# Halo row moves for the vector-engine convolution channels shifted from the scalar engine to the vector engine, with a semaphore of their own

A Trainium2 kernel in raw Bass, reviewed for correctness before it was run.

## The reference

~~~python
import numpy as np
import jax
import jax.numpy as jnp
def _softmax(x, axis=-1):
    return jax.nn.softmax(x, axis=axis)
def _gelu(x):
    return jax.nn.gelu(x, approximate=True)
def _silu(x):
    return jax.nn.silu(x)
def _sigmoid(x):
    return jax.nn.sigmoid(x)
def _layernorm(x, axis=-1, eps=1e-5):
    m = jnp.mean(x, axis=axis, keepdims=True)
    v = jnp.var(x, axis=axis, keepdims=True)
    return (x - m) / jnp.sqrt(v + eps)
def _scatter_add(tgt, idx, src, axis=0):
    return tgt.at[idx].add(src)
def _segment_sum(src, seg, n):
    return jax.ops.segment_sum(src, seg, n)
kernel_name = 'mk_conv_preact_d2_conv_nhwc192_845b2f'
def setup_inputs(seed: int = 0):
    np.random.seed(seed)
    _w = jnp.asarray
    def _rec_inputs():
        import jax
        import jax.numpy as jnp
        _gk = jax.random.key(seed)
        x = -0.0002221 + 1 * jax.random.normal(jax.random.fold_in(_gk, 1), (8, 128, 128, 192), jnp.float32)
        return x
    x = _rec_inputs()
    def _L0_conv_setup():
        import jax, jax.numpy as jnp
        import numpy as np
        from jax import lax
        B, H, W, C = (8, 128, 128, 192)
        NUM_HEADS = 4
        EPS = 1e-12
        def _l2_normalize(x, axis=-1):
            sq = jnp.sum(x * x, axis=axis, keepdims=True)
            return x * lax.rsqrt(jnp.maximum(sq, EPS))
        key = jax.random.key(seed)
        k1, k2, k3, k4 = jax.random.split(key, 4)
        x = jax.random.normal(k1, (B, H, W, C), dtype=jnp.float32)
        qkv_w = jax.random.normal(k2, (C, 3 * C), dtype=jnp.float32) * 0.05
        dw_w = jax.random.normal(k3, (3, 3, 1, 3 * C), dtype=jnp.float32) * 0.05
        proj_w = jax.random.normal(k4, (C, C), dtype=jnp.float32) * 0.05
        temperature = jnp.ones((NUM_HEADS, 1, 1), dtype=jnp.float32)
        return {'x': x, 'qkv_w': qkv_w, 'dw_w': dw_w, 'proj_w': proj_w, 'temperature': temperature}
    _L0_conv_all = _L0_conv_setup()
    _L0_conv_in = {k: v for k, v in _L0_conv_all.items() if k in ('qkv_w', 'dw_w', 'proj_w', 'temperature', )}
    del _L0_conv_all
    def _L1_conv_setup():
        import jax, jax.numpy as jnp
        import numpy as np
        G = 16
        K = 3
        key = jax.random.key(seed)
        feature = jax.random.normal(key, (2, 128, 192, 192), dtype=jnp.float32)
        return {'feature': feature}
    _L1_conv_all = _L1_conv_setup()
    _L1_conv_in = {k: v for k, v in _L1_conv_all.items() if k in ()}
    del _L1_conv_all
    return {
        "x": x,
        "L0_conv_qkv_w": _L0_conv_in["qkv_w"],
        "L0_conv_dw_w": _L0_conv_in["dw_w"],
        "L0_conv_proj_w": _L0_conv_in["proj_w"],
        "L0_conv_temperature": _L0_conv_in["temperature"],
    }
def reference(x, L0_conv_qkv_w, L0_conv_dw_w, L0_conv_proj_w, L0_conv_temperature):
    import jax
    import jax.numpy as jnp
    def _L0_conv_ref(x, qkv_w, dw_w, proj_w, temperature):
        import jax, jax.numpy as jnp
        import numpy as np
        from jax import lax
        B, H, W, C = (8, 128, 128, 192)
        NUM_HEADS = 4
        EPS = 1e-12
        def _l2_normalize(x, axis=-1):
            sq = jnp.sum(x * x, axis=axis, keepdims=True)
            return x * lax.rsqrt(jnp.maximum(sq, EPS))
        b, h, w, c = x.shape
        heads = NUM_HEADS
        c_head = c // heads
        hw = h * w
        qkv = jnp.einsum('bhwc,cd->bhwd', x, qkv_w)
        qkv = lax.conv_general_dilated(qkv, dw_w, window_strides=(1, 1), padding='SAME', dimension_numbers=('NHWC', 'HWIO', 'NHWC'), feature_group_count=3 * c)
        q, k, v = jnp.split(qkv, 3, axis=-1)
        q = q.reshape(b, heads, c_head, hw)
        k = k.reshape(b, heads, c_head, hw)
        v = v.reshape(b, heads, c_head, hw)
        q = _l2_normalize(q, axis=-1)
        k = _l2_normalize(k, axis=-1)
        attn = jnp.einsum('bncs,bnds->bncd', q, k)
        attn = attn * temperature[None]
        attn = jax.nn.softmax(attn, axis=-1)
        out = jnp.einsum('bncd,bnds->bncs', attn, v)
        out = out.reshape(b, h, w, c)
        out = jnp.einsum('bhwc,cd->bhwd', out, proj_w)
        return out
    def _L1_conv_ref(feature):
        import jax, jax.numpy as jnp
        import numpy as np
        G = 16
        K = 3
        B, C, H, W = feature.shape
        Cg = C // G
        Hm, Wm = (H - K + 1, W - K + 1)
        L = Hm * Wm
        slices = [feature[:, :, ki:ki + Hm, kj:kj + Wm] for ki in range(K) for kj in range(K)]
        patches = jnp.stack(slices, axis=2)
        motif = patches.reshape(B, G, Cg * 9, L).reshape(B, G, 9, Cg, L)
        gram = jnp.einsum('bgjcl,bgjdl->bgjcd', motif, motif)
        sq = jnp.einsum('bgjcl,bgjcl->bgjc', motif, motif)
        d2 = sq[..., :, None] + sq[..., None, :] - 2.0 * gram
        eye = jnp.eye(Cg, dtype=bool)
        d2 = jnp.where(eye, jnp.inf, d2)
        nn_idx = jnp.argmin(d2, axis=-1)
        u_max = jnp.max(nn_idx, axis=-1)
        c_max = jnp.sum(nn_idx == u_max[..., None], axis=-1).astype(feature.dtype)
        motif_nn = jnp.take_along_axis(motif, u_max[..., None, None], axis=3)
        term = jnp.floor(motif * motif_nn * c_max[..., None, None] / Cg)
        batch_mask = (jnp.arange(B) != 0).astype(feature.dtype).reshape(B, 1, 1, 1, 1)
        out_ser = motif * batch_mask + term
        ser2 = out_ser.reshape(B, G, 9 * Cg, L).reshape(B, G, Cg, 9, Hm, Wm)
        out = jnp.zeros((B, G, Cg, H, W), feature.dtype)
        for k in range(K * K):
            ki, kj = (k // K, k % K)
            out = out.at[:, :, :, ki:ki + Hm, kj:kj + Wm].add(ser2[:, :, :, k])
        return out.reshape(B, C, H, W)
    def _gn(v, G=32, eps=1e-5):
        B_, H_, W_, C_ = v.shape
        g = v.reshape(B_, H_, W_, G, C_ // G)
        m = jnp.mean(g, axis=(1, 2, 4), keepdims=True)
        s = jnp.var(g, axis=(1, 2, 4), keepdims=True)
        return ((g - m) / jnp.sqrt(s + eps)).reshape(v.shape)
    def _ln_c(v, eps=1e-6):
        m = jnp.mean(v, axis=-1, keepdims=True)
        s = jnp.var(v, axis=-1, keepdims=True)
        return (v - m) / jnp.sqrt(s + eps)
    def _ln_t(v, eps=1e-5):
        m = jnp.mean(v, axis=-1, keepdims=True)
        s = jnp.var(v, axis=-1, keepdims=True)
        return (v - m) / jnp.sqrt(s + eps)
    def _to_tokens(v):
        B_, H_, W_, C_ = v.shape
        return v.reshape(B_, H_ * W_, C_)
    def _from_tokens(t, like):
        return t.reshape(like.shape)
    x = x + _L0_conv_ref(_gn(x), L0_conv_qkv_w, L0_conv_dw_w, L0_conv_proj_w, L0_conv_temperature)
    x = x + _L1_conv_ref(_gn(x))
    return x
_drawn_inputs = setup_inputs
def setup_inputs(seed=0):
    import zlib
    import numpy as np
    out = dict(_drawn_inputs(seed))
    spreads = {'L0_conv_temperature': (1.0, 0.2)}
    factors = {}
    for name, (base, spread) in spreads.items():
        noise = np.random.default_rng([zlib.crc32(name.encode()), seed]).standard_normal(out[name].shape)
        drawn = base * np.exp(spread * noise) if base else spread * noise
        out[name] = jnp.asarray(drawn.astype(out[name].dtype))
    for name, factor in factors.items():
        out[name] = (out[name] * factor).astype(out[name].dtype)
    return out
~~~

## The kernel before

This version passed the check below.

Parts that the change does not touch are left out, as marked.

~~~python
from contextlib import ExitStack
import numpy as np
import concourse.bass as bass
from concourse import mybir
F32 = mybir.dt.float32
BF16 = mybir.dt.bfloat16
U32 = mybir.dt.uint32
ALU = mybir.AluOpType
ACT = mybir.ActivationFunctionType
AX = mybir.AxisListType.X
H, W, C = 128, 128, 192
PLANE = W * C
IMG = H * PLANE
GROUPS, GC = 32, 6
HEADS, CH = 4, 48
THIRD = 64
SEG = 16384 // THIRD
MG, MC = 16, 8
HM, WM = W - 2, C - 2
NW = 9 * MC
PAD = 512
MAGIC = 12582912.0
WB = 5
FR = 8
NF = W // FR
HALO = FR + 2
# ... lines 27 to 89 left out
EDGES = [(1, 2, 1), (1, 0, -1), (2, 2, 1), (2, 3, 1), (2, 0, -1), (2, 1, -1)]
DVE_T, PE_T, POOL_T = range(5), (6,), (5, 7, 8)
STATS, QKV0, MIX0, QKV1, MIX1, NORM, GRAM, FOLD = range(8)
TAPS = 5
TAPS_AT = (9, 12, 15, 17, 19, 21, 23, 25, 27)
STEPS = 9
def motif_kernel(nc, x, qkv_w, dw_w, proj_w, temp, cst_d, out, B):
    x1d = nc.dram_tensor("x1_rows", [IMG], F32, kind="Internal").ap()
    xnd = nc.dram_tensor("x1_normed", [PAD + IMG + PAD], F32, kind="Internal").ap()
    vd = nc.dram_tensor("v_pieces", [128, CH * SEG], F32, kind="Internal").ap()
# ... lines 100 to 103 left out
    ARENA = 43880
    ctx = ExitStack()
    with ctx:
        def sb(name, shape, dt=F32):
            return ctx.enter_context(nc.sbuf_tensor(name, shape, dt))
        def sem(name):
            return ctx.enter_context(nc.semaphore(name))
# ... lines 111 to 125 left out
        left_b = sb("left_b", [128, 3, 2 * C], BF16)
        diag = sb("diag", [128, len(PE_T), 9, 128])
        idxa = sb("idxa", [128, NF], U32)
        idxb = sb("idxb", [MG, 9, NF], U32)
        arena = sb("arena", [128, ARENA])
        left_f = arena[:, 20000:20000 + 6 * C]
        bank = [ctx.enter_context(nc.psum_tensor(f"bank{i}", [128, 512], F32)) for i in range(8)]
        QUARTER = 16 * 2 * C
# ... lines 134 to 151 left out
        NQ = CH * SEG
        qb = arena[:, 0:NQ]
        kb = arena[:, NQ:2 * NQ]
        o0 = 2 * NQ
        pre = arena[:, o0:o0 + 9 * 6 * 130].rearrange("p (t r c) -> p t r c", t=9, r=6)
        o0 += 9 * 6 * 130
        xa = arena[:, o0:o0 + 1536].rearrange("p (s f) -> p s f", s=2)
# ... lines 159 to 184 left out
        VB = 2 * NQ
# ... lines 186 to 191 left out
        FW = C + 4
# ... lines 193 to 200 left out
        GN = MG * NW
        gs = arena[0:NW, o1:o1 + GN].rearrange("p (g m) -> p g m", g=MG)
        sels = arena[:, 38912:38912 + 21 * NW]
        gi = arena[0:NW, o1 + GN:o1 + 2 * GN].rearrange("p (g m) -> p g m", g=MG)
        gt = arena[0:NW, o1 + 2 * GN:o1 + 3 * GN].rearrange("p (g m) -> p g m", g=MG)
        gif = arena[0:NW, o1 + GN:o1 + 2 * GN]
        sqm = small[0:NW, 0:16]
        d8 = small[0:NW, 128:256].rearrange("p (g c) -> p g c", g=MG)
        e8 = small[0:NW, 256:384].rearrange("p (g c) -> p g c", g=MG)
        dmin = small[0:NW, 16:32]
        best = small[0:NW, 32:48]
        bt = small[0:MG, 384:456].rearrange("p (j c) -> p j c", j=9)
        beq = small[0:MG, 456:528].rearrange("p (j c) -> p j c", j=9)
        tb = [small[0:MG, 528 + 9 * i:537 + 9 * i] for i in range(8)]
        offc = small[0:MG, 608:626]
        ib = small[0:MG, 640:640 + 9 * NF].rearrange("p (j n) -> p j n", j=9)
        rep = small[:, 800:818]
        ta = small[:, 818:827]
        ca = small[:, 827:828]
        ck = small[:, 828:837]
        tk = small[:, 840:921].rearrange("p (k j) -> p k j", k=9)
        ia = small[:, 924:924 + NF]
        CF = FR * C
        HF = HALO * C
        o2 = 0
        def ring(n, size):
            nonlocal o2
            got = [arena[:, o2 + size * i:o2 + size * (i + 1)] for i in range(n)]
            o2 += n * size
            return got
        ff = ring(4, CF)
        fx = ring(4, CF)
        hh = ring(4, HF)
        yy = ring(2, CF)
        zz = ring(4, CF)
        gg = [a.bitcast(BF16) for a in ring(4, CF // 2)]
        fm = ring(2, CF)
        assert o2 <= ARENA, o2
        def rows(a):
            return a.rearrange("p (r w) -> p r w", w=C)
        names = ("first_loaded0 first_loaded1 first_read first_chain setup_chain setup_dma setup_done phase_done turn_in turn_on turn_in2 turn_on2 "
                 "xs0 xs1 xs2 xs3 stored next_loaded0 next_loaded1 next_read rows_ready quarter_chain quarter_ready mv_ready mean_ready dev_ready var_ready veps_ready std_ready wide_ready col_ready gn_ready "
                 "xa_loaded transposed xt_ready qkv_done pre_ready halo_done conv_done squared v_stored "
                 "gram_done norm_done nrm_ready root_ready lg_ready exp_ready ablk_ready at_done "
                 "v_loaded v_copied xr_loaded0 xr_loaded1 mixed mix_out projected x1_ready x1_stored0 x1_stored1 "
                 "fk_loaded0 fk_loaded1 fk_padded fs_ready r_done r_out g_done g_out gi_ready sq_done best_ready bt_done idx_ready offc_ready rep_done "
                 "ff_loaded0 ff_loaded1 ff_loaded2 ff_loaded3 hh_loaded0 hh_loaded1 hh_loaded2 hh_loaded3 "
                 "y_ready z_ready g_ready summed base_ready out_ready out_stored0 out_stored1 "
                 "cnt_loaded pe_conv tap_ready tap_used sels_loaded dve_chain pool_chain act_chain border_done").split()
        S = {n: sem(n) for n in names}
        keep = {"first_loaded0", "first_loaded1", "first_read", "first_chain", "setup_chain", "setup_dma", "setup_done", "turn_in", "turn_on", "turn_in2", "turn_on2"} | {f"hh_loaded{i}" for i in range(4)}
        cleared = [S[n] for n in names if n not in keep]
        setup_chain = S["setup_chain"]
        first_loaded, first_read, first_chain = (S["first_loaded0"], S["first_loaded1"]), S["first_read"], S["first_chain"]
        next_loaded = (S["next_loaded0"], S["next_loaded1"])
        setup_dma, setup_done, phase_done = S["setup_dma"], S["setup_done"], S["phase_done"]
        turn_in, turn_on, turn_in2, turn_on2 = S["turn_in"], S["turn_on"], S["turn_in2"], S["turn_on2"]
        def end_phase(eng, ph):
            eng.drain().then_inc(phase_done, 1)
            eng.wait_ge(phase_done, 5 * (ph + 1))
        def end_image(eng):
            eng.drain().then_inc(turn_in, 1)
            eng.wait_ge(turn_on, 1)
            eng.drain().then_inc(turn_in2, 1)
            eng.wait_ge(turn_on2, 1)
            eng.drain()
        def y_at(n, k):
            return 18 * (n // 2) + 2 * k + n % 2 + 1
        def fold_rows(n, ki):
            return max(0, ki - FR * n), min(FR, HM + ki - FR * n)
        def adds_before(p):
            return 8 * (p // 9) + max(p % 9, 1)
        SD = 16 * 16
        block = ctx.enter_context(nc.Block())
        @block.sync
        def _(sp):
            sp.dma_start(cst[:, :], cst_d[:, 0:cnt_at]).then_inc(setup_dma, 16)
            sp.dma_start(left_f, cst_d[:, left_at:left_at + 6 * C]).then_inc(setup_dma, 16)
            sp.dma_start(w_lo[:, :], qkv_w[0:128, :]).then_inc(setup_dma, 16)
            sp.dma_start(w_hi[0:64, 0, :], qkv_w[128:192, :]).then_inc(setup_dma, 16)
            sp.dma_start(w_hi[64:128, 1, :], qkv_w[128:192, :]).then_inc(setup_dma, 16)
            sp.dma_start(dwt[0:64, :, :], dw_w).then_inc(setup_dma, 16)
# ... lines 283 to 300 left out
            with sp.Fori(0, B) as b:
# ... lines 302 to 305 left out
                for hp in range(2):
                    for n in range(STEPS + 3):
                        if n < STEPS:
                            g = STEPS * hp + n
                            if g:
                                sp.wait_ge(S["transposed"], 3 * g)
                            for s in range(2):
                                row = 64 * hp + 32 * s + (4 * n - 3 if n else -1)
                                k = 4 if n else 2
                                def pixels(lo, hi, src):
                                    sp.dma_start(xa[lo:hi, s, 0:k * C], src.rearrange("(p f) -> p f", p=hi - lo)).then_inc(S["xa_loaded"], 16)
                                if row < 0:
                                    pixels(0, 64, xb[0:PLANE])
                                    pixels(64, 128, xb[0:PLANE])
                                elif row + k > H:
                                    pixels(0, 96, xb[row * PLANE:H * PLANE])
                                    pixels(96, 128, xb[(H - 1) * PLANE:H * PLANE])
                                else:
                                    pixels(0, 128, xb[row * PLANE:(row + k) * PLANE])
                        if n >= 4:
                            m = n - 3
                            sp.wait_ge(S["v_copied"], 3 * (8 * hp + m))
                            sp.dma_start(vd[:, 1536 * (m - 1):1536 * m], vst[0]).then_inc(S["v_stored"], 16)
                    sp.wait_ge(S["v_stored"], 128 * (hp + 1))
                    def load_v():
                        for s in range(2):
                            for j in range(3):
                                for a in range(2):
                                    src = vd[64 * s:64 * s + 64, :].rearrange("e (r a j w) -> j a r e w", a=2, j=3, w=128)
                                    sp.dma_start(vb[64 * s + j:64 * s + CH:3, :, a, :], src[j, a]).then_inc(S["v_loaded"], 16)
                    sp.wait_ge(S["conv_done"], 40 * (hp + 1))
                    sp.wait_ge(S["tap_used"], 192 * (hp + 1))
                    load_v()
# ... lines 339 to 354 left out
                for i in range(4):
                    if i < 3:
                        sp.wait_ge(S["gn_ready"], 2 + i)
                    else:
                        sp.wait_ge(S["quarter_ready"], 1)
                    sp.dma_start(pairs(xnd[PAD:PAD + IMG], 16 * i, 16),
# ... lines 361 to 410 left out
        def _(pool):
# ... lines 412 to 423 left out
            with pool.Fori(0, B):
                end_phase(pool, STATS)
                for hp in range(2):
                    pool.memset(pre[:, :, :, 0:130:129], 0.0)
                    if hp == 0:
                        pool.drain()
                        pool.memset(pre[0:64, :, 4, 1:129], 0.0)
                    pool.drain().then_inc(S["border_done"], 1)
                    for n in range(1, STEPS):
                        for q, t in enumerate(POOL_T):
                            q += 3 * (8 * hp + n - 1)
                            a = pool_acc[t]
                            if t > 5 and q > 2:
                                pool.wait_ge(S["v_copied"], 3 * (8 * hp + n - 1))
                            for j in range(1, 9):
# ... lines 439 to 442 left out
                                if j == 1:
                                    first = taps[9 * q % TAPS]
                                if j == 8 and t == 5:
                                    dst = kb[:, 1536 * (n - 1):1536 * n].rearrange("p (w c) -> p w c", c=3)[:, :, 2]
                                pool.tensor_tensor(dst, first, new, ALU.add).then_inc(S["tap_used"], 1)
# ... lines 448 to 459 left out
                def load_neighbours(n, k):
                    src = xnd.rearrange("(n a) -> n a", a=1)
                    if k == 0:
                        if n >= 4:
                            pool.wait_ge(S["y_ready"], y_at(n - 4, 8))
                        pool.indirect_dma_start(hh[n % 4], None, src,
                                                bass.IndirectOffsetOnAxis(ap=idxa[:, n:n + 1], axis=0)).then_inc(S[f"hh_loaded{n % 4}"], 16)
                    else:
                        pool.wait_ge(S["y_ready"], y_at(n, k - 1))
                        i = 8 - k
                        pool.indirect_dma_start(hh[n % 4][16 * i:16 * i + 16, :], None, src,
                                                bass.IndirectOffsetOnAxis(ap=idxb[:, i + 1, n:n + 1], axis=0)).then_inc(S[f"hh_loaded{n % 4}"], 16)
                def base(n):
# ... lines 473 to 475 left out
                    f, m = rows(ff[n % 4]), rows(fm[n % 2])
                    parts = [(0, 1, 0), (1, 2, 1), (2, FR, 2)] if n == 0 else \
                        [(0, FR - 2, 2), (FR - 2, FR - 1, 1), (FR - 1, FR, 0)] if n == NF - 1 else [(0, FR, 2)]
                    for a, z, kind in parts:
                        last = pool.tensor_tensor(m[:, a:z, :], f[:, a:z, :],
# ... lines 481 to 494 left out
                            base(n)
                        if k == 6:
                            base(n + 1)
                end_phase(pool, FOLD)
                end_image(pool)
        @block.scalar
        def _(act):
            act.wait_ge(setup_done, 3)
            with act.Fori(0, B):
                def root(k):
                    act.wait_ge(S["veps_ready"], k + 1)
                    nc.scalar.activation(dev, var, ACT.Sqrt).then_inc(S["std_ready"], 1)
                root(0)
                end_phase(act, STATS)
                for hp in range(2):
                    def take_transposed(n):
                        g = STEPS * hp + n
                        k = 4 if n else 2
                        if g > 1:
                            act.wait_ge(S["qkv_done"], 9 * (g - 1))
                        for j in range(3):
                            act.wait_ge(S["transposed"], 3 * g + j + 1)
                            dst = xlo[g % 2][:, j, 0:k * 128] if j < 2 else xhi[g % 2][:, 0:k * 128]
                            c = 1 if j == 2 else 0
                            nc.scalar.activation(dst.rearrange("p (q v) -> p q v", v=k),
                                                 bank[j][:, 0:k * 128].rearrange("p (v q) -> p q v", v=k),
                                                 ACT.Identity, scale=gnp[:, c:c + 1],
                                                 bias=gnp[:, 2 + c:3 + c]).then_inc(S["xt_ready"], 1)
                    def squares(n, half):
                        act.wait_ge(S["conv_done"], 40 * hp + 5 * n)
                        act.wait_ge(S["tap_used"], 8 * (3 * (8 * hp + n) - 2))
                        for c in range(6 * (n - 1) + 3 * half, 6 * (n - 1) + 3 * half + 3):
                            for z, buf in enumerate((qb, kb)):
                                a_n[0] += 1
                                if a_n[0] > 1:
                                    act.wait_ge(S["act_chain"], a_n[0] - 1)
                                nc.scalar.activation(junk, buf[:, c * SEG:(c + 1) * SEG], ACT.Square,
                                                     accum_out=sq[:, CH * z + c:CH * z + c + 1]).then_inc(S["act_chain"], 1)
                    def move_up(n, t):
                        if n > 1 and t in DVE_T:
                            act.wait_ge(S["conv_done"], 40 * hp + 5 * (n - 2) + t + 1)
                        elif n > 1 and t in PE_T:
                            act.wait_ge(S["pe_conv"], 8 * hp + n - 1)
                        elif n > 1:
                            act.wait_ge(S["tap_ready"], 9 * (3 * (8 * hp + n - 2) + POOL_T.index(t) + 1))
                        else:
                            act.wait_ge(S["pre_ready"], 81 * hp + t + 1)
                        nc.scalar.activation(pre[:, t, 0:2, 1:129], pre[:, t, 4:6, 1:129], ACT.Copy).then_inc(S["halo_done"], 1)
                    def sort_v(n):
                        if n > 1 or hp:
                            act.wait_ge(S["v_stored"], 16 * (8 * hp + n - 1))
                        for t in range(3):
                            if t == 0:
                                act.wait_ge(S["pe_conv"], 8 * hp + n)
                                made = bank[6][:, :]
                            else:
                                act.wait_ge(S["tap_used"], 24 * (8 * hp + n - 1) + 8 * (t + 1))
                                made = pool_acc[6 + t]
                            for z in range(2):
                                w0 = (3 * z + t) // 2
                                dst = vst[0].rearrange("p (r a q w) -> p r a q w", a=2, q=128, w=3)[:, :, (z + t) % 2, :, w0]
                                src = made.rearrange("p (r q z) -> p r q z", z=2, q=128)[:, :, :, z]
                                last = nc.scalar.activation(dst, src, ACT.Copy)
                            last.then_inc(S["v_copied"], 1)
                    def tap_products(n, first, last_):
                        for m in range(first, last_):
                            t, j = POOL_T[m // 9], m % 9
                            p = 27 * (8 * hp + n - 1) + m
                            act.wait_ge(S["pre_ready"], 81 * hp + 9 * n + t + 1)
                            if p >= TAPS:
                                act.wait_ge(S["tap_used"], adds_before(p - TAPS))
                            nc.scalar.activation(taps[p % TAPS].rearrange("p (r w) -> p r w", w=128),
                                                 pre[:, t, j // 3:j // 3 + 4, j % 3:j % 3 + 128], ACT.Copy,
                                                 scale=dwt[:, t, j:j + 1]).then_inc(S["tap_ready"], 1)
                    if hp == 0:
                        a_n = [0]
                    take_transposed(0)
                    for n in range(STEPS):
                        if n:
                            move_up(n, 0)
                        else:
                            act.wait_ge(S["border_done"], hp + 1)
                        for t in range(9):
                            i = 81 * hp + 9 * n + t
                            if n > 1 and t < 8:
                                tap_products(n - 1, TAPS_AT[t], TAPS_AT[t + 1])
                            if n and t < 8:
                                move_up(n, t + 1)
                            if t == 7 and n < STEPS - 1:
                                take_transposed(n + 1)
                            act.wait_ge(S["qkv_done"], i + 1)
                            if n:
                                act.wait_ge(S["halo_done"], 72 * hp + 9 * (n - 1) + t + 1)
                            src = bank[3 + i % 3]
                            if n == 0:
                                parts = [(0, 64, 1, 2), (64, 128, 0, 2)] if hp == 0 else [(0, 128, 0, 2)]
                                first = 4
                            else:
                                parts = [(0, 64, 0, 4), (64, 128, 0, 3)] if hp and n == STEPS - 1 else [(0, 128, 0, 4)]
                                first = 2
                            for a, z, r0, r1 in parts:
                                last = nc.scalar.activation(
                                    pre[a:z, t, first + r0:first + r1, 1:129],
                                    src[a:z, 128 * r0:128 * r1].rearrange("p (r w) -> p r w", w=128), ACT.Copy)
                            if hp and n == STEPS - 1:
                                last = nc.scalar.activation(pre[64:128, t, 5, 1:129], w_hi[64:128, 0, 0:128], ACT.Copy)
                            last.then_inc(S["pre_ready"], 1)
                        if n:
                            tap_products(n, 0, 3)
                        if n >= 2:
                            sort_v(n - 1)
                        if n:
                            tap_products(n, 3, 6)
                        if n >= 2:
                            squares(n - 1, 0)
                        if n:
                            tap_products(n, 6, 9)
                        if n >= 2:
                            squares(n - 1, 1)
                    tap_products(STEPS - 1, 9, 27)
                    squares(STEPS - 1, 0)
                    squares(STEPS - 1, 1)
                    act.wait_ge(S["act_chain"], 96 * (hp + 1))
                    act.drain().then_inc(S["squared"], 1)
                    sort_v(STEPS - 1)
                    for s in range(2):
                        r = slice(64 * s, 64 * s + CH)
                        act.wait_ge(S["nrm_ready"], 2 * hp + s + 1)
                        nc.scalar.activation(nsq[r, 0:49], nrm[r, 0:49], ACT.Sqrt).then_inc(S["root_ready"], 1)
                    for s in range(2):
                        r = slice(64 * s, 64 * s + CH)
                        act.wait_ge(S["lg_ready"], 2 * hp + s + 1)
# ... lines 627 to 654 left out
                for n in range(0, NF, 2):
                    for k in range(9):
                        for c in (n, n + 1):
# ... lines 658 to 663 left out
                            nc.scalar.activation(rows(zz[at_ % 4])[:, r0:r1, kj:kj + WM],
                                                 rows(yy[c % 2])[:, r0:r1, kj:kj + WM], ACT.Copy,
                                                 bias=MAGIC if k % 2 == 0 else -MAGIC).then_inc(S["z_ready"], 1)
                end_phase(act, FOLD)
                end_image(act)
        @block.vector
        def _(dve):
            dve.wait_ge(setup_done, 3)
            dve.wait_ge(setup_dma, SD)
            for i, t in enumerate(PE_T):
                for j in range(9):
                    last = nc.vector.tensor_scalar(diag[:, i, j, :], c_("ident"), dwt[:, t, j:j + 1], None, ALU.mult)
# ... lines 676 to 683 left out
            dve.wait_ge(first_read, 4)
            for g in range(GROUPS):
                last = nc.vector.bn_aggr(mvx[:, g, :], bsx[:, g, :])
            last.then_inc(first_read, 1)
            dve.wait_ge(first_read, 5)
            with dve.Fori(0, B) as b:
                chain = [0]
                def link(ins):
                    chain[0] += 1
                    ins.then_inc(S["dve_chain"], 1)
                    dve.wait_ge(S["dve_chain"], chain[0])
                def group_stats(k):
                    m_ = (mvx, mv)[k]
                    if k:
                        link(nc.vector.tensor_tensor(dev, mvh[:, :, 0], mv[:, :, 0], ALU.subtract))
                        link(nc.vector.tensor_tensor(mv, mvh, mv, ALU.add))
                        link(nc.vector.tensor_scalar(mv, mv, 0.5, None, ALU.mult))
                        link(nc.vector.scalar_tensor_tensor(dev, dev, 0.25, dev, ALU.mult, ALU.mult))
                        nc.vector.tensor_tensor(mv[:, :, 1], mv[:, :, 1], dev, ALU.add).then_inc(S["mv_ready"], 1)
                        dve.wait_ge(S["mv_ready"], 1)
                    dve.wait_ge(S["mean_ready"], k + 1)
                    link(nc.vector.tensor_copy(mean, bank[0][:, 0:GROUPS]))
                    link(nc.vector.tensor_tensor(dev, m_[:, :, 0], mean, ALU.subtract))
                    link(nc.vector.tensor_tensor(dev, dev, dev, ALU.mult))
                    nc.vector.tensor_tensor(var, dev, m_[:, :, 1], ALU.add).then_inc(S["dev_ready"], 1)
                    dve.wait_ge(S["var_ready"], k + 1)
                    nc.vector.tensor_scalar(var, bank[1][:, 0:GROUPS], 1e-5, None, ALU.add).then_inc(S["veps_ready"], 1)
                    dve.wait_ge(S["std_ready"], k + 1)
                    link(nc.vector.reciprocal(rstd, dev))
                group_stats(0)
                link(nc.vector.scalar_tensor_tensor(nbias, mean, -1.0, rstd, ALU.mult, ALU.mult))
                for z, a in enumerate((rstd, nbias)):
                    w_ = wide[:, z, 0:C].rearrange("p (g c) -> p g c", c=GC)
                    link(nc.vector.tensor_copy(w_, a.rearrange("p (g a) -> p g a", a=1).to_broadcast([128, GROUPS, GC])))
                    nc.vector.tensor_copy(wide[:, z, C:256], wide[:, z, 128:192]).then_inc(S["wide_ready"], 1)
                dve.wait_ge(S["col_ready"], 1)
                nc.vector.tensor_copy(gnp, bank[2][:, 0:4]).then_inc(S["gn_ready"], 1)
                end_phase(dve, STATS)
                for hp in range(2):
                    for n in range(1, STEPS):
                        for ts in ((0, 1), (2, 3, 4)):
                            summed = [0, 0, 0]
                            def tap(t, j):
                                return pre[:, t, j // 3:j // 3 + 4, j % 3:j % 3 + 128]
                            for j in range(9):
                                for t in ts:
                                    a = acc[t % 3].rearrange("p (r w) -> p r w", w=128)
                                    if j:
                                        dve.wait_ge(S["dve_chain"], summed[t % 3])
                                    else:
                                        dve.wait_ge(S["pre_ready"], 81 * hp + 9 * n + t + 1)
                                        done = 40 * hp + 5 * (n - 1) + max(t - 2, 0)
                                        if done > 0:
                                            dve.wait_ge(S["conv_done"], done)
                                    if j == 0:
                                        ins = nc.vector.tensor_scalar(a, tap(t, 0), dwt[:, t, 0:1], None, ALU.mult)
                                    elif j < 8:
                                        ins = nc.vector.scalar_tensor_tensor(a, tap(t, j), dwt[:, t, j:j + 1], a, ALU.mult, ALU.add)
                                    else:
                                        dst = (qb, kb)[t // 3][:, 1536 * (n - 1):1536 * n]
                                        dst = dst.rearrange("p (r w c) -> p r w c", w=128, c=3)[:, :, :, t % 3]
                                        nc.vector.scalar_tensor_tensor(dst, tap(t, 8), dwt[:, t, 8:9], a, ALU.mult, ALU.add).then_inc(S["conv_done"], 1)
                                        continue
                                    ins.then_inc(S["dve_chain"], 1)
                                    chain[0] += 1
                                    summed[t % 3] = chain[0]
                    for s in range(2):
                        r = slice(64 * s, 64 * s + CH)
                        dve.wait_ge(S["norm_done"], hp + 1)
                        nc.vector.tensor_scalar(nrm[r, 0:49], bank[3 + s][r, 0:49], 1e-12, None, ALU.max).then_inc(S["nrm_ready"], 1)
                    for s in range(2):
                        r = slice(64 * s, 64 * s + CH)
                        dve.wait_ge(S["root_ready"], 2 * hp + s + 1)
                        link(nc.vector.reciprocal(rn[r, 0:49], nsq[r, 0:49]))
                        link(nc.vector.tensor_tensor(rq[r, :], rn[r, 0:1], tcol[r, hp:hp + 1], ALU.mult))
                        link(nc.vector.scalar_tensor_tensor(lg[r, :], bank[s][r, 0:CH], rq[r, :], rn[r, 1:49], ALU.mult, ALU.mult))
                        link(nc.vector.tensor_reduce(mx[r, :], lg[r, :], AX, ALU.max))
                        nc.vector.tensor_scalar(nmx[r, :], mx[r, :], -1.0, None, ALU.mult).then_inc(S["lg_ready"], 1)
                    for s in range(2):
                        r = slice(64 * s, 64 * s + CH)
                        dve.wait_ge(S["exp_ready"], 2 * hp + s + 1)
                        link(nc.vector.reciprocal(rsum[r, :], ssum[r, :]))
                        nc.vector.tensor_scalar(ablk[r, 64 * s:64 * s + CH], ex[r, :], rsum[r, :], None, ALU.mult).then_inc(S["ablk_ready"], 1)
                    dve.wait_ge(S["at_done"], hp + 1)
                    nc.vector.tensor_copy(at[:, :], bank[5][:, 0:96])
                    end_phase(dve, QKV0 + 2 * hp)
                    for j in range(8):
                        dve.wait_ge(S[f"xr_loaded{j % 2}"], 64 * hp + 16 * (j // 2 + 1))
                        if j >= 2 or hp:
                            dve.wait_ge(S[f"x1_stored{j % 2}"], 64 * hp + 16 * (j // 2))
                        for r in range(4):
                            i = 4 * j + r
                            dve.wait_ge(S["projected"], 32 * hp + i + 1)
                            nc.vector.tensor_tensor(x1t[j % 2][:, r, :], xr[j % 2][:, r, :], bank[4 + i % 3][:, 0:384], ALU.add).then_inc(S["x1_ready"], 1)
                        dve.wait_ge(S["x1_ready"], 32 * hp + 4 * (j + 1))
                        rc = x1t[j % 2].rearrange("p r (a c) -> p (r a) c", c=C)
                        at_ = 6 * j
                        for g in range(GROUPS):
                            last = nc.vector.bn_stats(bst[:, g, at_:at_ + 6], rc[:, :, GC * g:GC * g + GC])
                        link(last)
                    for g in range(GROUPS):
                        last = nc.vector.bn_aggr((mvh, mv)[hp][:, g, :], bst[:, g, :])
# ... lines 786 to 880 left out
                def above(n, k):
# ... lines 882 to 887 left out
                    nc.vector.scalar_tensor_tensor(rows(gg[at_ % 4])[:, r0:r1, kj:kj + WM],
                                                   rows(zz[at_ % 4])[:, r0:r1, kj:kj + WM],
                                                   -MAGIC if k % 2 == 0 else MAGIC,
                                                   rows(yy[n % 2])[:, r0:r1, kj:kj + WM],
                                                   ALU.add, ALU.is_gt).then_inc(S["g_ready"], 1)
# ... lines 893 to 900 left out
                for n in range(0, NF, 2):
                    for k in range(9):
                        product(n, k)
                        if k == 0 and n:
                            finish(n - 2)
                        product(n + 1, k)
                        if k == 0 and n:
                            finish(n - 1)
                        above(n, k)
# ... lines 910 to 916 left out
        def _(pe):
# ... lines 918 to 921 left out
            with pe.Fori(0, B):
# ... lines 923 to 936 left out
                for hp in range(2):
                    def transposes(n):
                        g = STEPS * hp + n
                        k = 4 if n else 2
                        dmas = 2 * (g + 1) + 1 + (1 if hp and n == STEPS - 1 else 0)
                        pe.wait_ge(S["xa_loaded"], 16 * dmas)
                        if g:
                            pe.wait_ge(S["xt_ready"], 3 * g)
                        xv = xa.rearrange("p s (v c) -> p s v c", c=C)
                        for j in range(2):
# ... lines 947 to 953 left out
                    def convolve(n, t):
                        pe.wait_ge(S["pre_ready"], 81 * hp + 9 * n + t + 1)
                        if hp or n > 1:
                            pe.wait_ge(S["v_copied"], 3 * (8 * hp + n - 2) + t - 5)
                        for j in range(9):
                            last = mm(bank[t][:, :], diag[:, t - 6, j, :], pre[:, t, j // 3:j // 3 + 4, j % 3:j % 3 + 128],
                                      start=(j == 0), stop=(j == 8))
                        last.then_inc(S["pe_conv"], 1)
                    transposes(0)
                    for n in range(STEPS):
                        k = 4 if n else 2
                        g = STEPS * hp + n
                        pe.wait_ge(S["xt_ready"], 3 * (g + 1))
                        if n + 1 < STEPS:
                            transposes(n + 1)
                        for t in range(9):
                            if n > 1 and t == 2:
                                convolve(n - 1, PE_T[0])
                            i = 9 * g + t
                            if i >= 3:
                                pe.wait_ge(S["pre_ready"], i - 2)
                            for s in range(2):
                                dst = bank[3 + i % 3][64 * s:64 * s + 64, 0:128 * k]
                                mm(dst, w_lo[:, 64 * t:64 * t + 64], xlo[g % 2][:, s, 0:128 * k], start=True, stop=False)
                                last = mm(dst, w_hi[:, s, 64 * t:64 * t + 64], xhi[g % 2][:, 0:128 * k], start=False, stop=True)
                            last.then_inc(S["qkv_done"], 1)
                    for t in PE_T:
                        convolve(STEPS - 1, t)
                    pe.wait_ge(S["xt_ready"], 3 * STEPS * (hp + 1))
                    pe.wait_ge(S["conv_done"], 40 * (hp + 1))
                    pe.wait_ge(S["tap_used"], 24 * (8 * hp + 8) - 16)
                    qv = qb.rearrange("p (c u) -> p u c", u=SEG)
                    kv = kb.rearrange("p (c u) -> p u c", u=SEG)
                    for u in range(SEG):
                        for s in range(2):
                            r = slice(64 * s, 64 * s + 64)
                            last = mm(bank[s][64 * s:64 * s + CH, 0:CH], qv[r, u, :], kv[r, u, :],
                                      start=(u == 0), stop=(u == SEG - 1))
                    pe.wait_ge(S["squared"], hp + 1)
                    for s in range(2):
                        r = slice(64 * s, 64 * s + 64)
# ... lines 995 to 1000 left out
                    KR = 64 + CH
# ... lines 1002 to 1023 left out
                def combine(g):
# ... lines 1025 to 1028 left out
                    for kj in range(3):
                        for wl in range(WB):
                            v = wl + 2 - kj
                            mm(dst, selv[0:120, kj, wl, :], rs[g % 2][0:120, :, v:v + 3], start=(kj == 0 and wl == 0), stop=False)
                    for n, (kj, a, _) in enumerate(EDGES):
                        v = a % 2 + 2 - kj
# ... lines 1035 to 1064 left out
                def add_up(n, k):
# ... lines 1066 to 1069 left out
                    if k == 0:
                        if n >= 2:
                            pe.wait_ge(S["out_ready"], n - 1)
                        for q in range(4):
                            kind = 0 if n == q == 0 else 2 if (n, q) == (NF - 1, 3) else 1
                            mm(bank[b0 + q][:, 0:384], ident_b[:, :], left_b[:, kind, :], start=True, stop=False, skip_group_check=True)
                    pe.wait_ge(S["g_ready"], at_)
# ... lines 1077 to 1089 left out
def kernel(x, L0_conv_qkv_w, L0_conv_dw_w, L0_conv_proj_w, L0_conv_temperature):
# ... lines 1091 to 1093 left out
    B = x.shape[0]
# ... lines 1095 to 1099 left out
    args = [nc.dram_tensor(f"in_{k}", a.shape, F32, kind="ExternalInput").ap() for k, a in arrays.items()]
    out = nc.dram_tensor("out", x.shape, F32, kind="ExternalOutput").ap()
# ... lines 1102 to 1105 left out
~~~

## The change

The depthwise convolution keeps a rolling six-row window per channel tile in `pre`, and before each step the last two rows are carried to the top. This version lets the vector engine carry those rows for the five tiles it convolves itself, directly after each tile's last tap. That takes five copies per step off the busy scalar engine. A new semaphore, `own_halo`, tells the scalar engine when a tile's window may be refilled, while `halo_done` now counts only tiles 5 to 8.

~~~diff
--- before.py
+++ after.py
@@ -239,9 +239,9 @@
         def rows(a):
             return a.rearrange("p (r w) -> p r w", w=C)
         names = ("first_loaded0 first_loaded1 first_read first_chain setup_chain setup_dma setup_done phase_done turn_in turn_on turn_in2 turn_on2 "
                  "xs0 xs1 xs2 xs3 stored next_loaded0 next_loaded1 next_read rows_ready quarter_chain quarter_ready mv_ready mean_ready dev_ready var_ready veps_ready std_ready wide_ready col_ready gn_ready "
-                 "xa_loaded transposed xt_ready qkv_done pre_ready halo_done conv_done squared v_stored "
+                 "xa_loaded transposed xt_ready qkv_done pre_ready halo_done own_halo conv_done squared v_stored "
                  "gram_done norm_done nrm_ready root_ready lg_ready exp_ready ablk_ready at_done "
                  "v_loaded v_copied xr_loaded0 xr_loaded1 mixed mix_out projected x1_ready x1_stored0 x1_stored1 "
                  "fk_loaded0 fk_loaded1 fk_padded fs_ready r_done r_out g_done g_out gi_ready sq_done best_ready bt_done idx_ready offc_ready rep_done "
                  "ff_loaded0 ff_loaded1 ff_loaded2 ff_loaded3 hh_loaded0 hh_loaded1 hh_loaded2 hh_loaded3 "
@@ -530,11 +530,9 @@
                                     act.wait_ge(S["act_chain"], a_n[0] - 1)
                                 nc.scalar.activation(junk, buf[:, c * SEG:(c + 1) * SEG], ACT.Square,
                                                      accum_out=sq[:, CH * z + c:CH * z + c + 1]).then_inc(S["act_chain"], 1)
                     def move_up(n, t):
-                        if n > 1 and t in DVE_T:
-                            act.wait_ge(S["conv_done"], 40 * hp + 5 * (n - 2) + t + 1)
-                        elif n > 1 and t in PE_T:
+                        if n > 1 and t in PE_T:
                             act.wait_ge(S["pe_conv"], 8 * hp + n - 1)
                         elif n > 1:
                             act.wait_ge(S["tap_ready"], 9 * (3 * (8 * hp + n - 2) + POOL_T.index(t) + 1))
                         else:
@@ -569,23 +567,24 @@
                     if hp == 0:
                         a_n = [0]
                     take_transposed(0)
                     for n in range(STEPS):
-                        if n:
-                            move_up(n, 0)
-                        else:
+                        if not n:
                             act.wait_ge(S["border_done"], hp + 1)
                         for t in range(9):
                             i = 81 * hp + 9 * n + t
                             if n > 1 and t < 8:
                                 tap_products(n - 1, TAPS_AT[t], TAPS_AT[t + 1])
-                            if n and t < 8:
+                            if n and 4 <= t < 8:
                                 move_up(n, t + 1)
                             if t == 7 and n < STEPS - 1:
                                 take_transposed(n + 1)
                             act.wait_ge(S["qkv_done"], i + 1)
                             if n:
-                                act.wait_ge(S["halo_done"], 72 * hp + 9 * (n - 1) + t + 1)
+                                if t in DVE_T:
+                                    act.wait_ge(S["own_halo"], 40 * hp + 5 * (n - 1) + t + 1)
+                                else:
+                                    act.wait_ge(S["halo_done"], 32 * hp + 4 * (n - 1) + t - 4)
                             src = bank[3 + i % 3]
                             if n == 0:
                                 parts = [(0, 64, 1, 2), (64, 128, 0, 2)] if hp == 0 else [(0, 128, 0, 2)]
                                 first = 4
@@ -719,8 +718,13 @@
                 dve.wait_ge(S["col_ready"], 1)
                 nc.vector.tensor_copy(gnp, bank[2][:, 0:4]).then_inc(S["gn_ready"], 1)
                 end_phase(dve, STATS)
                 for hp in range(2):
+                    def move_own(t):
+                        nc.vector.tensor_copy(pre[:, t, 0:2, 1:129], pre[:, t, 4:6, 1:129]).then_inc(S["own_halo"], 1)
+                    for t in DVE_T:
+                        dve.wait_ge(S["pre_ready"], 81 * hp + t + 1)
+                        move_own(t)
                     for n in range(1, STEPS):
                         for ts in ((0, 1), (2, 3, 4)):
                             summed = [0, 0, 0]
                             def tap(t, j):
@@ -731,8 +735,9 @@
                                     if j:
                                         dve.wait_ge(S["dve_chain"], summed[t % 3])
                                     else:
                                         dve.wait_ge(S["pre_ready"], 81 * hp + 9 * n + t + 1)
+                                        dve.wait_ge(S["own_halo"], 40 * hp + 5 * (n - 1) + t + 1)
                                         done = 40 * hp + 5 * (n - 1) + max(t - 2, 0)
                                         if done > 0:
                                             dve.wait_ge(S["conv_done"], done)
                                     if j == 0:
@@ -742,8 +747,11 @@
                                     else:
                                         dst = (qb, kb)[t // 3][:, 1536 * (n - 1):1536 * n]
                                         dst = dst.rearrange("p (r w c) -> p r w c", w=128, c=3)[:, :, :, t % 3]
                                         nc.vector.scalar_tensor_tensor(dst, tap(t, 8), dwt[:, t, 8:9], a, ALU.mult, ALU.add).then_inc(S["conv_done"], 1)
+                                        if n < STEPS - 1:
+                                            dve.wait_ge(S["conv_done"], 40 * hp + 5 * (n - 1) + t + 1)
+                                            move_own(t)
                                         continue
                                     ins.then_inc(S["dve_chain"], 1)
                                     chain[0] += 1
                                     summed[t % 3] = chain[0]
~~~

## The check

The check is the build for the chip, then a run in the instruction-level simulator with its race detector on. The run must end, and the outputs must be finite and agree with the reference within bounds. The ways it can end:

A. it passes
B. a data race: two accesses to the same memory (SBUF, PSUM or DRAM) that nothing orders, a PSUM bank conflict among them
C. a semaphore race: a wait that different increments can meet, or an increment or clear that is not ordered with a wait and can change what the wait sees
D. deadlock or hang: instructions wait on each other for ever, whether the build finds the cycle, the simulator stops, or the run times out
E. NaN or inf turns up in an output or on the way
F. wrong values: finite, but they differ from the reference by more than the check allows
G. a read of memory that was never written or still holds another tile's data, or an access out of bounds
H. the build refuses the kernel: no space, an operand or instruction that the hardware rules do not allow, or a check of the builder such as low-precision accumulation
I. the chip stops the program with an error

## The review, before the run

**Counts of `own_halo`.** Each half issues five initial moves under `for t in DVE_T`. Steps n = 1..7 then issue five more each, under `if n < STEPS - 1`. That is 5 + 35 = 40 per half, which matches the `40 * hp` base. The groups `(0, 1)` and `(2, 3, 4)` finish in the order 0..4, so value `40*hp + 5*(n-1) + t + 1` is exactly the move of tile t made for step n. The last wait, hp = 1, n = 8, t = 4, asks for 80, and 80 is the total. Only the vector engine increments the semaphore, so no other increment can meet a wait.

**Counts of `halo_done`.** `if n and 4 <= t < 8: move_up(n, t + 1)` gives tiles 5..8, four per step and 32 per half. The wait `32*hp + 4*(n-1) + t - 4` asks for +1 at t = 5 and +4 at t = 8. Each `move_up` is issued one iteration before its wait. The visible code waits on `halo_done` nowhere else.

**`pre` rows 0:2, tiles 0..4.** The readers are taps 0..5 of the nine on the vector engine.
- Taps 0..7 are closed through `dve_chain`. The last tap is closed by `dve.wait_ge(S["conv_done"], 40 * hp + 5 * (n - 1) + t + 1)` before `move_own(t)`.
- The next step's first tap waits for `own_halo`, so the same-engine read after write has a semaphore. The next move of that tile is also ordered after the previous one.

**`pre` rows 2:6, tiles 0..4.** The scalar engine refills them after waiting on `own_halo`. That increment follows both the move's read of rows 4:6 and the `conv_done` wait, so it covers every tap read that the removed `conv_done` wait used to cover. The move's source was written before `pre_ready`, which the vector engine waits for.

**Start of a half.** Rows 4:6 come from the scalar engine, plus the Pool memset of row 4 on partitions 0..63 when hp = 0. The scalar engine waits for `border_done` before it writes. The vector engine waits for `pre_ready` at `81*hp + t + 1`, so the Pool write is ordered through it. All of columns 1..128 are written before the copy, and columns 0 and 129 are not moved.

**Arena reuse, the least trusted place.** `VB = 2 * NQ` places the loaded v pieces on top of `pre`, and `load_v` starts before the phase ends, on `conv_done` at `40 * (hp + 1)` and `tap_used`. A move after step 8 would race with that DMA, but the guard stops moves at step 7. Each step-8 convolution first waits for its tile's `own_halo`, so `conv_done` reaching 40 covers every move.

**Deadlock.** The scalar engine at step n, tile t, needs the vector engine to finish step n-1, tile t. That needs only `pre_ready` values the scalar engine issued in step n-1. Step 0 does not wait on `own_halo`, so the initial moves can run. `squares(n-1)` waits for step n-1 convolutions whose inputs are already in place. Pool's and PE's waits are unchanged, and so is the position of `move_up` for tiles 5..8.

**Other accumulators.** `acc[t % 3]` reuse is still held by `done`. The move does not touch `chain` or `summed`, so `dve_chain` values stay right.

**Clears.** `own_halo` is not in `keep`, so it is in `cleared`. Every increment is waited for within its image, and `end_image` drains. The list grows from 100 to 101 names, against the 256 hardware semaphores on the core that the Trainium skill's main page gives, of which some are reserved.

**Operands and numerics.** The copy is fp32, SBUF to SBUF, over [128, 2, 128] with separate source and destination rows, so a two-port mode sees no overlap (the skill's VectorE page warns about overlapping operands). It copies the same values the scalar engine copied. Sharing a port with Pool costs time only.

The remaining doubt is code not shown, such as another use of `halo_done`.

Chances: A 93%, B 2%, C 1%, D 2%, E 0.3%, F 0.7%, G 0.4%, H 0.5%, I 0.1%.

Forecast: A.

## The result

The version passed the check.

## Which parts matter

Each of these was run through the same check:

- the change without its part at lines 587 to 587 (from `act.wait_ge(S["halo_done"], 72 * hp + 9 * (n - 1) + t + 1)`) of the kernel before: deadlocked ("DeadlockException: Deadlock detected! / simulate(): machine quiescent with 42 timeline(s) still parked — deadlock: /   core 0 I-10365: parked on DeviceAcquire { device: Engine { engine: PE, component: WAIT_STAGE }, role: OTHER, parts: DeviceParts { mask: 65535, mode: 0 } }")
- the change without its part at lines 735 to 746 (from `done = 40 * hp + 5 * (n - 1) + max(t - 2, 0)`) of the kernel before: deadlocked ("DeadlockException: Deadlock detected! / simulate(): machine quiescent with 41 timeline(s) still parked — deadlock: /   core 0 I-10219: parked on DeviceAcquire { device: Engine { engine: PE, component: WAIT_STAGE }, role: OTHER, parts: DeviceParts { mask: 65535, mode: 0 } }")

## Why

**The refill wait counts what the new code produces.** The change splits the carried rows between two engines and two counters. `halo_done` now gets four increments per step, from `if n and 4 <= t < 8: move_up(n, t + 1)`. The wait `32 * hp + 4 * (n - 1) + t - 4` asks for 1 to 4 at t = 5..8 of the first half's step 1, and each move is issued one iteration earlier.

The run with line 587 left in its old form shows the cost of a mismatch. The old wait is `72 * hp + 9 * (n - 1) + t + 1`, which at hp = 0, n = 1, t = 0 asks for `halo_done` to reach 1. In code order this wait comes first. The first increment, `move_up(1, 5)`, stands at t = 4 of the same step in the same scalar stream. The scalar engine therefore waits on its own later instruction.

By count it stops after nine `pre_ready` increments, and PE, which needs `pre_ready` at i - 2, can pass i = 11 but not i = 12. The run did end in "Deadlock detected!". The one line printed names a PE instruction, not a semaphore, so the cycle is read from the code.

**The per-step moves feed the `own_halo` wait.** Each half gives five initial moves and five for each of n = 1..7, so 40, matching the base `40 * hp`. The last wait asks for 80, which is the image's total.

The second run dropped the whole part at 735 to 746: both the vector engine's `own_halo` wait and the `move_own(t)` after each last tap. Only the five initial moves remain in the first half. At n = 2, t = 0 the scalar engine asks for 6. The next increment lies later in the vector engine's code, at the start of hp = 1. Before it stands that engine's own n = 2 convolution, which waits for `pre_ready` at 19. The scalar engine would issue that increment only after its `own_halo` wait. Each waits for the other, and the run deadlocked.

**Rows 0:2 of tiles 0 to 4.** The last tap's read ends before the move's write because of `dve.wait_ge(S["conv_done"], 40 * hp + 5 * (n - 1) + t + 1)`; earlier taps are chained through `dve_chain`. The next step's first tap follows the move because of the `own_halo` wait, and also through its `pre_ready` wait, since the scalar engine refills that tile only after its own wait on `own_halo`. Without the `conv_done` wait only queue order would hold the move's write behind the last tap's read, but that tap reads rows 2:6, which the move does not write. Between the move and the next tap the semaphore order matters because the Trainium skill's VectorE page says the pipeline drain does not make a same-engine read after write safe. Dropping either wait alone: not run.

**Rows 2:6 of the same tiles.** The scalar engine's refill waits on `own_halo`. That increment comes after the move has read rows 4:6 and after the last tap. It therefore replaces the deleted `conv_done` branch of `move_up` as well as the old halo wait.

**Start and end of a half.** The initial moves wait for `pre_ready` at `81 * hp + t + 1`, which also carries the Pool border writes through `border_done`. At the end, `if n < STEPS - 1` stops the moves. Without that guard a half would make 45 moves, the base 40 would no longer fit the second half, and a late copy could touch `pre` while `load_v` runs, since `VB = 2 * NQ` is the offset where `pre` begins. Not run.

**Not settled.** The passing run shows the whole set is sufficient for this check. The two shortened runs show that the matching count is needed and that the part holding the moves is needed. They do not separate the move from the wait beside it, and no run shows how the counters' clearing would fail.

## On a chip

The pass leaves speed open: the SBUF skill page says a vector copy in a two-port mode and a GpSimd instruction exclude each other, and Pool can be adding taps while the new fp32 copies run. For the values, the same-engine hazard that the VectorE page measured on trn2 is covered here by semaphore waits in the code. Nothing shown is a run on a chip.

## The review in hindsight

The review forecast A and was right. The deciding step was counting both semaphores over all trips: "5 + 35 = 40 per half, which matches the `40 * hp` base" and "four per step and 32 per half". The two deadlocked runs break exactly these counts, one by keeping the old threshold, the other by removing most of the increments.

The second good step was noticing that the new increment follows the `conv_done` wait, so it "covers every tap read that the removed `conv_done` wait used to cover". That closes the obvious suspicion about the deleted branch.

There is one real flaw, without effect. The review says the list "grows from 100 to 101 names". Counting the nine strings before the change gives 12 + 20 + 9 + 8 + 10 + 15 + 8 + 8 + 9 = 99, so the change makes it 100. Either figure is below the 256 on the core, of which some are reserved, that it was compared with.

## What to carry to other kernels

When part of a job moves to another engine, recount every semaphore that job incremented: a wait left on the old count can ask for an increment that stands later in the waiter's own stream, as the first shortened run did. Check that the per-trip producer of a new counter exists for every trip the waiter counts, not only for the first, as the second run shows. When the work lands on the engine that also reads the result, look for a semaphore wait that orders the two, directly or through another engine, or an explicit `drain()` between them, because the VectorE skill page says the pipeline drain after each op does not make a same-engine read after write safe.
